# A change to a kernel

A Trainium2 kernel in raw Bass. Each change is traced through the code before it is run; then its result is given, and at the end why.

## The inputs

From the reference program:

~~~python
kernel_name = 'mk_early_fusion_d2_tok_img256_r4_ecc6dc'
~~~

The reference program's inputs, by name, type and shape:

~~~text
x: float32 [8, 1, 1024, 64]
txt: float32 [8, 32, 64]
L0_tok_d_gamma_batched: float32 [1024, 1024]
L0_tok_Wq: float32 [64, 64]
L0_tok_bq: float32 [64]
L0_tok_Wk: float32 [64, 64]
L0_tok_bk: float32 [64]
L0_tok_Wv: float32 [64, 64]
L0_tok_bv: float32 [64]
L0_tok_Wo: float32 [64, 64]
L0_tok_bo: float32 [64]
L0_tok_prelu_a: float32 []
L0_attn_qkv_w: float32 [64, 192]
L0_attn_qkv_b: float32 [192]
L0_attn_proj_w: float32 [64, 64]
L0_attn_proj_b: float32 [64]
L0_attn_rpb_table: float32 [127, 8]
L0_ffn_gate_w: float32 [64, 16]
L0_ffn_gate_b: float32 [16]
L0_ffn_w1: float32 [16, 64, 128]
L0_ffn_b1: float32 [16, 128]
L0_ffn_w2: float32 [16, 128, 64]
L0_ffn_b2: float32 [16, 64]
L0_ffn_gamma: float32 [64]
L0_ffn_beta: float32 [64]
L1_attn_Wq: float32 [64, 64]
L1_attn_Wkv: float32 [128, 64]
L1_attn_Wproj: float32 [64, 64]
L1_attn_bproj: float32 [64]
L1_ffn_ln1_w: float32 [64]
L1_ffn_ln2_w: float32 [64]
L1_ffn_wq: float32 [64, 64]
L1_ffn_wk: float32 [32, 64]
L1_ffn_wv: float32 [32, 64]
L1_ffn_wo: float32 [64, 64]
L1_ffn_router_w: float32 [8, 64]
L1_ffn_w1: float32 [8, 170, 64]
L1_ffn_w2: float32 [8, 64, 170]
L1_ffn_w3: float32 [8, 170, 64]
~~~

## The kernel

This version passes the check below. Parts that the changes do not touch are left out, as marked.

~~~python
from contextlib import ExitStack
import numpy as np
import concourse.bass as bass
from concourse import mybir
F32 = mybir.dt.float32
BF16 = mybir.dt.bfloat16
U32 = mybir.dt.uint32
ALU = mybir.AluOpType
ACT = mybir.ActivationFunctionType
AX = mybir.AxisListType
P = 128
B = 8
TX = 1024
TT = 32
N = TX + TT
C = 64
NT = 9
FULL = 8
NPAD = NT * P
# ... lines 20 to 24 left out
class Names:
    def __init__(self, nc, ctx, const, stage):
        self.nc, self.ctx, self.const, self.stage = nc, ctx, const, stage
        self.side = ("left", "right")[const["building"] % 2]
    def sb(self, name, shape, dt=F32):
        return self.ctx.enter_context(self.nc.sbuf_tensor(f"{self.stage}_{name}", shape, dt, side=self.side))
    def sems(self, *names):
        held, made = self.const["held"][self.const["building"]]
        new = [held.enter_context(self.nc.semaphore(f"{self.stage}_{n}")) for n in names]
        made.extend(new)
        return new
    def pool_dma(self, const, n):
        return [const["ctx"].enter_context(self.nc.semaphore(f"{self.stage}_pool_dma{i}")) for i in range(n)]
def enter(eng, const, who):
    no, done = const["no"], const["done"]
# ... lines 40 to 54 left out
    no = const["no"]
# ... lines 56 to 60 left out
    numbers = sorted(sem.num for sem in const["held"][no - 2][1])
# ... lines 62 to 71 left out
    no = const["no"]
    fetch = const["fetch"].pop(no + 1, None)
# ... lines 74 to 83 left out
    fetch = const["fetch"].pop(const["no"], None)
    if fetch is not None:
        fetch(sp)
def rows(t):
    return P if t < FULL else TT
def apart(eng, const):
    eng.sem_inc(const["passed"], 1)
def build_constants(nc, const):
    with ExitStack() as ctx:
        zeroed, made = (const["ctx"].enter_context(nc.semaphore(n)) for n in ("cst_zeroed", "cst_made"))
# ... lines 94 to 103 left out
def at_least(eng, sem, value):
    if not isinstance(value, int) or value > 0:
        eng.wait_ge(sem, value)
def by_two(eng, step):
    step(0, 0, True, False)
    for it in range(0, (B - 2) // 2):
        for u in range(2):
            step(it * 2 + (1 + u), (1 + u) % 2, False, False)
    step(B - 1, (B - 1) % 2, False, True)
def two_ahead(eng, step):
    for it in range(0, (B - 2) // 2):
# ... lines 115 to 118 left out
def arrived(eng, sems, b, par, n=1):
    eng.wait_ge(sems[par], (b // 2 + 1) * 16 * n if isinstance(b, int) else (b - par) * 8 * n + 16 * n)
def token_mix(nc, a, const, ps, h_out):
# ... lines 122 to 125 left out
    ACC, SIDE = (2, 3), (5, 6, 7)
    QK_BANK, V_BANK = (7, 5, 6, 7), 5
    with ExitStack() as ctx:
        nm = Names(nc, ctx, const, "mix")
# ... lines 130 to 134 left out
        wf = nm.sb("wf", [P, V0 + C])
        wr = nm.sb("wr", [P, V0 + C])
        wA = nm.sb("wA", [P, V0 + C], BF16)
        wB = nm.sb("wB", [P, V0 + C], BF16)
        wC = nm.sb("wC", [P, V0 + C], BF16)
# ... lines 140 to 145 left out
        xs = nm.sb("xs", [P, nt, 4, C], BF16)
        x1 = nm.sb("x1", [P, TX], BF16)
        x2 = nm.sb("x2", [P, TX], BF16)
# ... lines 149 to 161 left out
        res = nm.sb("res", [P, nt, C])
# ... lines 163 to 166 left out
        S = dict(zip(names, nm.sems(*names)))
# ... lines 168 to 172 left out
        def beside(b, par, first, last, n, end_parts, front_parts):
# ... lines 174 to 176 left out
            for at, part in front_parts:
# ... lines 178 to 183 stand in the diff
            enter(sp, const, "sp")
            sp.dma_start(wvT[:, :], a["L0_tok_WvT2"]).then_inc(S["w_in"], 16)
            sp.dma_start(wo[:, :], a["L0_tok_Wo"]).then_inc(S["w_in"], 16)
            sp.dma_start(bvb[:, :], a["L0_tok_bv_cols"]).then_inc(S["w_in"], 16)
            for r in range(2):
                half = slice(r * C, (r + 1) * C)
                sp.dma_start(wf[half, 0:V0], a["L0_tok_wqqkk"]).then_inc(S["w_in"], 16)
# ... lines 191 to 194 left out
            def load(b, par):
                sp.dma_start(x[:, par, :, :], a["x"][bass.ds(b, 1), 0].rearrange("b (t p) c -> p (b t) c", p=P))\
                    .then_inc(x_in[par], 16)
# ... lines 198 to 202 left out
            def store(b):
                sp.wait_ge(S["res_made"], b + 1)
                sp.dma_start(h_img[bass.ds(b, 1), 0:TX, :].rearrange("b (t p) c -> p (b t) c", p=P), res[:, :, :])\
                    .then_inc(S["stored"], 16)
# ... lines 207 to 223 left out
            def front(b, par):
                pool.wait_ge(S["hi_made"], b + 1)
                pool.tensor_tensor(xrest[:, :, :], x[:, par, :, :], xs[:, :, 0, :], ALU.subtract).then_inc(S["rest_made"], 1)
                pool.wait_ge(S["mid_made"], b + 1)
                pool.tensor_tensor(xs[:, :, 2, :], xrest[:, :, :], xs[:, :, 1, :], ALU.subtract).then_inc(S["low_made"], 1)
# ... lines 229 to 293 left out
            def step(b, par, first, last):
                for n in range(NS):
                    scores(b, par, n + 2, last)
                    if n % 2:
                        weigh(b, par, n // 2)
                    beside(b, par, first, last, n, end_parts, front_parts)
# ... lines 300 to 336 left out
                def mid(i):
                    act.wait_ge(S["qrest_made"], b * 4 + i + 1)
                    dst = mid2[:, i, :] if i < 2 else kB[:, par, (i % 2) * BANK:(i % 2 + 1) * BANK]
                    act.activation(dst, rest2[:, i, :], ACT.Identity).then_inc(S["qmid_made"], 1)
# ... lines 341 to 381 left out
        def _(dve):
            enter(dve, const, "dve")
            def rest(i):
                def part(b, par):
                    dve.wait_ge(S["qhi_made"], b * 4 + i + 1)
                    src = hi2[:, i, :] if i < 2 else kA[:, par, (i % 2) * BANK:(i % 2 + 1) * BANK]
                    dve.scalar_tensor_tensor(rest2[:, i, :], ps[:, QK_BANK[i], :], bqk[:, i // 2:i // 2 + 1], src, ALU.add,
                                             ALU.subtract).then_inc(S["qrest_made"], 1)
                return part
# ... lines 391 to 418 left out
            def step(b, par, first, last):
                for n in range(NS):
                    dve.wait_ge(S["s_mm"], b * NS + n + 1)
                    at_least(dve, S["pv_mm"], b * nt + n // 2 - 1)
                    dve.tensor_tensor(g[:, n % 4, :], ps[:, n % 2, :], gamT[:, n // 2, (n % 2) * BANK:(n % 2 + 1) * BANK],
                                      ALU.mult).then_inc(S["g_made"], 1)
                    beside(b, par, first, last, n, end_parts, front_parts)
# ... lines 426 to 428 left out
            dve.tensor_tensor(wr[:, :], wf[:, :], wA[:, :], ALU.subtract).then_inc(S["wr_made"], 1)
            dve.wait_ge(S["wb_made"], 1)
            dve.tensor_tensor(wC[C:P, :], wr[C:P, :], wB[C:P, :], ALU.subtract).then_inc(S["wc_made"], 1)
# ... lines 432 to 436 left out
                    .then_inc(S["gt_cp"], 1)
# ... lines 438 to 447 stand in the diff
    dve.tensor_scalar(var[:, 0:n], stats[:, 0:n, 1], LN_EPS, None, ALU.add).then_inc(var_made, 1)
    dve.wait_ge(root_made, k + 1)
    dve.reciprocal(rstd[:, 0:n], sq[:, 0:n]).then_inc(rstd_made, 1)
def heads_prep(nc, a, const, ps, h_in, qt_d, kt_d, qs_d, v_d, vt_d):
    H, D = 8, 8
    R = 64
    with ExitStack() as ctx:
        nm = Names(nc, ctx, const, "pre")
# ... lines 456 to 462 left out
        xT = nm.sb("xT", [C + 1, NPAD])
# ... lines 464 to 466 left out
        rest = nm.sb("rest", [P, 5, 2, 2 * C])
# ... lines 468 to 481 left out
        v_out = nm.sems("v_out0", "v_out1")
# ... lines 483 to 487 left out
        def parts(x, m, slot0, n, step=1):
# ... lines 489 to 500 stand in the diff
            first_loads(sp, const)
            sp.wait_ge(zeroed, 6)
            def load(b, par):
                arrived_rows(sp, b)
                src = h_b[bass.ds(b, 1), :, :]
                sp.dma_start(h[:, par, 0:FULL, :], src[:, 0:TX, :].rearrange("b (t p) c -> p (b t) c", p=P)).then_inc(h_in_s[par], 16)
                for r in (0, TT):
                    sp.dma_start(h[r:r + TT, par, FULL, :], src[:, TX:N, :].rearrange("b n c -> (b n) c")).then_inc(h_in_s[par], 16)
# ... lines 509 to 657 left out
        def _(dve):
# ... lines 659 to 695 left out
            def low(b, m):
                n = tiles(m)
                for s, (x, got, slot, has) in enumerate(((qs, 5, 5, 3), (ks, 0, 0, 2))):
                    dve.wait_ge((qmid_made, kmid_made)[s], b * NB + m + 1)
                    dve.tensor_tensor(parts(x, m, slot, 1)[:, :, 0, :],
                                      rest[:, m, s, 0:n * C].rearrange("p (a d) -> p a d", d=D),
                                      parts(x, m, has, 1)[:, :, 0, :], ALU.subtract).then_inc(low_made, 1)
            def step(b, par, first, last):
# ... lines 704 to 724 left out
                dve.wait_ge(k_out, b * 16)
                for s, x in enumerate((qT, kT)):
                    dve.tensor_copy(x[:, :, TX:N], ps[:, 2, :].bitcast(BF16)[:, s * 4 * TT:(s + 1) * 4 * TT]
# ... lines 728 to 737 stand in the diff
    stage = "cau"
    U = 4
    PPB = kt_d.shape[1]
# ... lines 741 to 743 left out
    D = 16
    DV = D + 1
    RING, MRING, QT = 4, 3, 3
# ... lines 747 to 768 left out
    with ExitStack() as ctx:
        nm = Names(nc, ctx, const, stage)
# ... lines 771 to 786 left out
        stored = nm.pool_dma(const, 2)
# ... lines 788 to 793 left out
        def ms_rows(col):
            return ms[:, :, :].rearrange("p t (s r) -> p t s r", r=P)[:, :, :, col]
        def body(eng, step):
# ... lines 797 to 804 stand in the diff
            def load(it, u):
                bi, pp = pair_of(it, u)
                if pp == 0:
                    arrived_heads(sp, (it * U + u) // PPB)
                for dst, src in ((qT[:, u, :, :], qt_d[bi, pp].rearrange("b w p n -> p (b w) n")),
# ... lines 810 to 812 left out
                    sp.dma_start(dst, src).then_inc(loads[u], 16)
            for u in range(U):
                load(0, u)
            for it in range(1, IT):
# ... lines 817 to 822 stand in the diff
            pool.memset(mask_kq[:, :], 0.0).then_inc(set_up, 1)
# ... lines 824 to 1004 left out
        def _(dve):
# ... lines 1006 to 1010 left out
            def make(k, u):
# ... lines 1012 to 1030 left out
                dve.tensor_tensor(ms_rows(RM + 2), mrest[:, :, :], ms_rows(RM + 1), ALU.subtract).then_inc(c_made, 1)
            def step(it, last):
                for u in range(U - 1 if last else U):
# ... lines 1034 to 1042 stand in the diff
    U, PPB = 4, 4
    pairs = B * PPB
    IT = pairs // U
    D = 8
    DV = D + 1
    QT, MRING, PRING = 2, 3, 4
# ... lines 1049 to 1063 left out
    with ExitStack() as ctx:
        nm = Names(nc, ctx, const, stage)
# ... lines 1066 to 1086 left out
        stored = nm.pool_dma(const, 2)
        loads = nm.sems("load0", "load1", "load2", "load3")
# ... lines 1089 to 1092 left out
        def body(eng, step):
# ... lines 1094 to 1104 stand in the diff
            first_loads(sp, const)
            def load(it, u):
                if u == 0:
                    arrived_heads(sp, it)
                bi = bass.ds(it, 1)
# ... lines 1110 to 1120 left out
            for u in range(U):
                load(0, u)
            for it in range(1, IT):
# ... lines 1124 to 1129 stand in the diff
# ... lines 1130 to 1311 left out
        def _(dve):
# ... lines 1313 to 1326 left out
            def make(k, u):
# ... lines 1328 to 1352 left out
                dve.tensor_tensor(ms_rows(2), mrest[:, :, :], ms_rows(1), ALU.subtract).then_inc(c_made, 1)
            def step(it, last):
                for u in range(U - 1 if last else U):
# ... lines 1356 to 1610 stand in the diff
MK = B * N // MN
EN = MN // 2
def moe(nc, a, const, ps, stage, relu, E, h_in, outer, h_out, gate_w, gate_b, norm_w, w1_d, b1_d, w3_d, w2_d, b2_d,
# ... lines 1614 to 1616 left out
    NW = 1 if relu else 2
    WC = NW * hidden
# ... lines 1619 to 1630 left out
    with ExitStack() as ctx:
        nm = Names(nc, ctx, const, stage)
        wf = nm.sb("wf", [P, WC])
# ... lines 1634 to 1652 left out
        x1 = nm.sb("x1", [P, 2, EN])
# ... lines 1654 to 1681 left out
        res = nm.sb("res", [P, MT, C])
# ... lines 1683 to 1688 left out
        S = dict(zip(names, nm.sems(*names)))
        h_sem = nm.sems("h_in0", "h_in1")
        block = const["block"]
        WB, SIDE, ACC = 4, 6, 7
# ... lines 1693 to 1708 left out
        def rows_of(d, k, s):
            return d[bass.ds(k * MN + s * EN, EN), :].rearrange("(t p) c -> p t c", p=P)
        def tiles_of(t, s):
            return t.rearrange("p (t s) c -> p s t c", s=2)[:, s, :, :]
# ... lines 1713 to 1718 stand in the diff
                if not relu:
                    sp.dma_start(wf[r:r + C, hidden:2 * hidden], w3_d).then_inc(S["w_in"], 16)
            if relu:
                sp.dma_start(gbias[:, :], gate_b.rearrange("(o c) -> o c", o=1).broadcast_to([P, E])).then_inc(S["vec_in"], 16)
                for i, n in enumerate(("L0_ffn_gamma", "L0_ffn_beta")):
                    sp.dma_start(gb[:, i, :], a[n].rearrange("(o c) -> o c", o=1).broadcast_to([P, C])).then_inc(S["vec_in"], 16)
# ... lines 1725 to 1731 stand in the diff
            first_loads(sp, const)
            def load(k, par):
                arrived_rows(sp, ((k + 1) * MN - 1) // N)
                for s in range(2):
                    sp.dma_start(tiles_of(h[:, par, :, :], s), rows_of(h_in, k, s)).then_inc(h_sem[par], 16)
# ... lines 1737 to 1757 left out
            def store(k):
                sp.wait_ge(S["res_made"], k + 1)
                for s in range(2):
                    sp.dma_start(rows_of(h_out, k, s), tiles_of(res[:, :, :], s)).then_inc(S["stored"], 16)
# ... lines 1762 to 1811 left out
            def step(k, par, first, last):
                for n in range(NH):
                    beside(k, par, first, last, n, end_parts, route_parts)
# ... lines 1815 to 1966 left out
        def _(dve):
# ... lines 1968 to 2129 left out
            if relu:
                dve.wait_ge(S["rows_in"], NROWS)
                for x in range(3):
# ... lines 2133 to 2136 left out
                    if x < 2:
                        dve.tensor_tensor(b2[:, (x + 1) % 2, :, :], b2[:, x % 2, :, :], b2s[:, x, :, :], ALU.subtract)\
                            .then_inc(S["b2_rest"], 1)
# ... lines 2140 to 2147 stand in the diff
    UN = 3 * EP
    HID = UN * P
    MT, EN = 8, BANK
# ... lines 2151 to 2165 left out
    with ExitStack() as ctx:
        nm = Names(nc, ctx, const, stage)
# ... lines 2168 to 2182 left out
        x1 = nm.sb("x1", [P, 2, EN])
# ... lines 2184 to 2205 left out
        res = nm.sb("res", [P, MT, C])
# ... lines 2207 to 2210 left out
        S = dict(zip(names, nm.sems(*names)))
# ... lines 2212 to 2230 left out
        def column(n):
# ... lines 2232 to 2244 stand in the diff
            first_loads(sp, const)
            def load(j, par):
                arrived_rows(sp, (j * 2 * EN + 2 * en(j) - 1) // N)
                for s in range(2):
                    sp.dma_start(tiles_of(h[:, par, :, :], j, s), rows_of(h_in, j, s)).then_inc(h_sem[par], 16)
# ... lines 2250 to 2261 left out
            def store(j):
                sp.wait_ge(S["side_read"], use_no["y_turn", j] + 1)
                for s in range(2):
                    sp.dma_start(rows_of(h_out, j, s), tiles_of(res[:, :, :], j, s)).then_inc(S["stored"], 16)
# ... lines 2266 to 2442 left out
                dve.tensor_reduce(ssum[:, 0:mt(j)], sqr[:, 0:mt(j), :], AX.X, ALU.add).then_inc(S["sum_made"], 1)
# ... lines 2444 to 2531 left out
def linear_attn(nc, a, const, ps, h_in, o_d):
    H, D = 8, 8
    DV = D + 1
    with ExitStack() as ctx:
        nm = Names(nc, ctx, const, "lin")
# ... lines 2537 to 2543 left out
        xT = nm.sb("xT", [C, N])
# ... lines 2545 to 2559 left out
        S = dict(zip(names, nm.sems(*names)))
        S.update(zip(("stored",), nm.pool_dma(const, 1)))
        h_sem = nm.sems("h_in0", "h_in1")
# ... lines 2563 to 2574 stand in the diff
            first_loads(sp, const)
            sp.wait_ge(S["zeroed"], 1)
            def load(b, par):
                arrived_rows(sp, b)
# ... lines 2579 to 2591 stand in the diff
            pool.memset(h[:, :, FULL, :], 0.0).then_inc(S["zeroed"], 1)
            pool.memset(va[:, :, C:C + 1], 1.0).then_inc(S["ones_set"], 1)
            tidy(pool, const)
            for b in range(0, B):
                pool.wait_ge(S["o_cp"], b * 3 + 3)
                pool.dma_start(o_d[bass.ds(b, 1), 0].rearrange("b r n -> (b r) n"), o[:, :]).then_inc(S["stored"], 16)
# ... lines 2598 to 2676 left out
        def _(dve):
# ... lines 2678 to 2729 left out
                    .then_inc(S["cb_made"], 1)
# ... lines 2731 to 2738 stand in the diff
    HR = HQ + HK
    with ExitStack() as ctx:
        nm = Names(nc, ctx, const, "cpr")
# ... lines 2742 to 2753 left out
        xT = nm.sb("xT", [C, NPAD])
# ... lines 2755 to 2773 left out
        S = dict(zip(names, nm.sems(*names)))
        S["v_out"], *u_out = nm.pool_dma(const, 3)
        h_sem = nm.sems("h_in0", "h_in1")
        qk_out = nm.sems("qk_out0", "qk_out1")
# ... lines 2778 to 2780 left out
        TILES = [(0, 4), (4, 8), (8, 9)]
        XT, QKV, TURN = 0, 2, 5
# ... lines 2783 to 2786 left out
        def copied(n):
            b, c = divmod(n, NTURN)
            e = TURNS[c][2]
            return S[f"{e}_cp"], b * len(by_engine[e]) + by_engine[e].index(c) + 1
# ... lines 2791 to 2802 stand in the diff
            first_loads(sp, const)
            sp.wait_ge(S["zeroed"], 5)
            def load(b, par):
                arrived_rows(sp, b)
                bi = bass.ds(b, 1)
                sp.dma_start(h[:, par, 0:FULL, :], h_b[bi, 0:TX, :].rearrange("b (t p) c -> p (b t) c", p=P)).then_inc(h_sem[par], 16)
                for r in (0, TT):
                    sp.dma_start(h[r:r + TT, par, FULL, :], h_b[bi, TX:N, :].rearrange("b n c -> (b n) c")).then_inc(h_sem[par], 16)
            def step(b, par, more):
                bi = bass.ds(b, 1)
# ... lines 2813 to 2965 left out
        def _(dve):
# ... lines 2967 to 3061 left out
            measure(1, 1)
# ... lines 3063 to 3072 stand in the diff
    f = np.outer(np.arange(n, dtype=np.float32), inv)
# ... lines 3074 to 3090 left out
    rest = np.zeros((rows_, experts_, C), np.float32)
# ... lines 3092 to 3126 left out
def program(nc, a, out):
    with ExitStack() as ctx:
        ps = ctx.enter_context(nc.psum_tensor("ps", [P, 8, BANK], F32))
        const = {
            "eye": ctx.enter_context(nc.sbuf_tensor("eye", [P, P], F32)),
            "eye16": ctx.enter_context(nc.sbuf_tensor("eye16", [P, P], BF16)),
            "ctx": ctx,
# ... lines 3134 to 3140 stand in the diff
        hid = [dram(f"hidden_{i}", [B * N, C]) for i in range(5)]
# ... lines 3142 to 3146 left out
        o_d = dram("o_d", [B, 2, 8 * 9, N])
# ... lines 3148 to 3155 left out
        stages = (
            token_mix(nc, a, const, ps, hid[0]),
            heads_prep(nc, a, const, ps, hid[0], qt_d, kt_d, qs_d, v_d, vt_d),
            attend_heads(nc, a, const, ps, qt_d, kt_d, qs_d, v_d, vt_d, o_d, a["corner"]),
            project(nc, a, const, ps, "prj", 8, 8, o_d, a["L0_attn_proj_w"], a["L0_attn_proj_b"], hid[0], hid[1]),
            moe(nc, a, const, ps, "mo0", True, 16, hid[1], None, hid[2], a["L0_ffn_gate_w"], a["L0_ffn_gate_b"], None,
# ... lines 3162 to 3178 left out
        for no in range(len(stages)):
            if no > 0:
                next(stages[no - 1], None)
# ... lines 3182 to 3188 stand in the diff
        for no in range(len(stages) - 2, len(stages)):
            const["held"][no][0].close()
# ... lines 3191 to 3204 left out
~~~

## The check

Each version is built for the chip and then run in the instruction-level simulator with its race detector on. The run must end, and the outputs must be finite and agree with the reference within bounds. A version can fail by a data race, a semaphore race, a deadlock, NaN or inf, wrong values, a read of memory that it has not written, or a refusal by the build. The simulator fills memory that was never written with NaN and refuses most reads of bytes that still belong to an earlier tile.

## Change 1, to the kernel above

~~~diff
--- before.py
+++ after.py
@@ -178,6 +178,11 @@
                 if at == n and not last:
                     part(b + 1, 1 - par)
         NW = 16 * 12
+        def ready(sp, b):
+            sp.wait_ge(S["stored"], 16 * (b + 1))
+            if b == 0:
+                sp.wait_ge(S["txt_out"], 16)
+        const["ready_of"][const["building"]] = ready
         yield None
         @block.sync
         def _(sp):
@@ -438,10 +443,6 @@
             dve.wait_ge(S["gt_cp"], NS)
             by_two(dve, step)
             activate(B - 1, (B - 1) % 2)
-        def ready(sp, b):
-            sp.wait_ge(S["stored"], 16 * (b + 1))
-            if b == 0:
-                sp.wait_ge(S["txt_out"], 16)
         yield ready
 def ln_scale(dve, stats, var, rstd, sq, sems, k, n):
     var_made, root_made, rstd_made = sems
@@ -489,12 +490,17 @@
             t = x[:, 2 * m:2 * m + tiles(m), :].rearrange("p t (h r) -> p (t h) r", r=R)
             t = t[:, :, (1 + slot0) * D:7 * D].rearrange("p a (s d) -> p a s d", d=D)
             return t[:, :, 0:(n - 1) * step + 1:step, :]
+        arrived_rows = const["ready_of"][const["building"] - 1]
+        def ready(sp, b):
+            for x in (q_out, k_out, vt_out, qs_out):
+                sp.wait_ge(x, 16 * (b + 1))
+            sp.wait_ge(v_out[b % 2], 64 * (b // 2 + 1))
+        const["ready_of"][const["building"]] = ready
         def fetch(sp):
             sp.dma_start(w[0:C, :], a["L0_attn_qkv_w"]).then_inc(w_in, 16)
             sp.dma_start(w[C:C + 1, :], a["L0_attn_qkv_b"].rearrange("(o c) -> o c", o=1)).then_inc(w_in, 16)
             sp.dma_start(t126[:, :], a["L0_attn_rpb_table"][126:127, :].broadcast_to([P, H])).then_inc(t_in, 16)
         yield fetch
-        arrived_rows = const["ready"]
         @block.sync
         def _(sp):
             enter(sp, const, "sp")
@@ -728,10 +734,6 @@
                                     .rearrange("p (u n) -> p u n", u=4)).then_inc(tail_cp, 1)
             norm(0, 0)
             by_two(dve, step)
-        def ready(sp, b):
-            for x in (q_out, k_out, vt_out, qs_out):
-                sp.wait_ge(x, 16 * (b + 1))
-            sp.wait_ge(v_out[b % 2], 64 * (b // 2 + 1))
         yield ready
 MASKED = -1e30
 def attend_causal(nc, a, const, ps, qt_d, kt_d, v_d, vt_d, o_d):
@@ -797,8 +799,12 @@
             for it in range(0, IT - 1):
                 step(it, False)
             step(IT - 1, True)
+        arrived_heads = const["ready_of"][const["building"] - 1]
+        def ready(sp, b):
+            for x in stored:
+                sp.wait_ge(x, 32 * PPB * (b + 1))
+        const["ready_of"][const["building"]] = ready
         yield None
-        arrived_heads = const["ready"]
         @block.sync
         def _(sp):
             enter(sp, const, "sp")
@@ -817,6 +823,7 @@
                 for u in range(U):
                     sp.wait_ge(pv_mm, (it * U + u + 1 - U) * NG)
                     load(it, u)
+            ahead(sp, const)
         @block.gpsimd
         def _(pool):
             enter(pool, const, "pool")
@@ -1034,9 +1041,6 @@
                     make(it * U + u + 1, (u + 1) % U)
             make(0, 0)
             body(dve, step)
-        def ready(sp, b):
-            for x in stored:
-                sp.wait_ge(x, 32 * PPB * (b + 1))
         yield ready
 def attend_heads(nc, a, const, ps, qt_d, kt_d, qs_d, v_d, vt_d, o_d, corner):
     stage = "att"
@@ -1094,11 +1098,15 @@
             for it in range(0, IT - 1):
                 step(it, False)
             step(IT - 1, True)
+        arrived_heads = const["ready_of"][const["building"] - 1]
+        def ready(sp, b):
+            for x in stored:
+                sp.wait_ge(x, 32 * PPB * (b + 1))
+        const["ready_of"][const["building"]] = ready
         def fetch(sp):
             sp.dma_start(t126[:, :], a["L0_attn_rpb_table"][126:127, :].broadcast_to([P, 8])).then_inc(t_in, 16)
             sp.dma_start(craw[:, :, :], corner).then_inc(t_in, 16)
         yield fetch
-        arrived_heads = const["ready"]
         @block.sync
         def _(sp):
             enter(sp, const, "sp")
@@ -1124,6 +1132,7 @@
                 for u in range(U):
                     sp.wait_ge(pv_mm, (it * U + u + 1 - U) * NG)
                     load(it, u)
+            ahead(sp, const)
         @block.gpsimd
         def _(pool):
             enter(pool, const, "pool")
@@ -1356,255 +1365,196 @@
                     make(it * U + u + 1, (u + 1) % U)
             make(0, 0)
             body(dve, step)
-        def ready(sp, b):
-            for x in stored:
-                sp.wait_ge(x, 32 * PPB * (b + 1))
         yield ready
 def project(nc, a, const, ps, stage, heads, D, o_d, w_in_d, bias_d, res_d, h_out, least=None):
     NO = o_d.shape[1]
     DV = D + 1
     HR = heads * DV
+    KW = C if bias_d is None else C + 1
     with ExitStack() as ctx:
         nm = Names(nc, ctx, const, stage)
         o = nm.sb("o", [HR, 2, NO, N])
-        den = nm.sb("den", [P, NT, heads])
-        osum = nm.sb("osum", [HR, 2, N])
-        rden = nm.sb("rden", [P, NT, heads])
-        att = nm.sb("att", [P, NT, C])
-        arest = nm.sb("arest", [P, NT, C])
-        xs = nm.sb("xs", [P, 2, NT, 4, C], BF16)
-        x1 = nm.sb("x1", [P, NPAD], BF16)
-        x2 = nm.sb("x2", [P, NPAD], BF16)
-        wf = nm.sb("wf", [P, C])
-        wr = nm.sb("wr", [P, C])
-        wA = nm.sb("wA", [P, C], BF16)
-        wB = nm.sb("wB", [P, C], BF16)
-        wC = nm.sb("wC", [P, C], BF16)
-        bias = nm.sb("bias", [P, C])
+        osum = nm.sb("osum", [HR, 2, N]) if NO == 2 else None
+        den = nm.sb("den", [P, 2, NT, heads])
+        rden = nm.sb("rden", [P, 2, NT, heads])
+        att = nm.sb("att", [P, 2, NT, C])
+        xT = nm.sb("xT", [P, 2, N])
+        w = nm.sb("w", [P, C])
         res = nm.sb("res", [P, 2, NT, C])
-        resb = nm.sb("resb", [P, NT, C])
-        hn = nm.sb("hn", [P, NT, C])
-        names = ("w_in", "wa_made", "wr_made", "wb_made", "wc_made", "tail_set", "sum_made", "ot_mm", "den_made",
-                 "rden_made", "att_made", "hi_made", "rest_made", "mid_made", "low_made", "xt_mm", "xt_cp", "resb_made",
-                 "y_mm", "hn_made", "stored")
-        S = dict(zip(names, nm.sems(*names)))
+        hn = nm.sb("hn", [P, 2, NT, C])
+        S = dict(zip(("w_in", "one_set", "sum_made", "ot_mm", "den_made", "rden_made", "att_made", "xt_mm", "xt_cp", "y_mm",
+                      "hn_made"),
+                     nm.sems("w_in", "one_set", "sum_made", "ot_mm", "den_made", "rden_made", "att_made", "xt_mm", "xt_cp",
+                             "y_mm", "hn_made")))
         o_in = nm.sems("o_in0", "o_in1")
         res_in = nm.sems("res_in0", "res_in1")
-        tail_in = nm.sems("tail_in0", "tail_in1")
+        stored = nm.sems("stored0", "stored1")
         block = const["block"]
+        XT, TAIL = 4, 256
         SPAN = [(0, 7), (7, 8), (8, 9)]
         res_b = res_d.rearrange("(b n) c -> b n c", n=N)
         out_b = h_out.rearrange("(b n) c -> b n c", n=N)
-        NW = 16 * (3 if bias_d is not None else 2)
+        parts = ((0, C), (C, HR)) if HR % 8 else ((0, HR),)
+        arrived_heads = const["ready_of"][const["building"] - 1]
+        def load(sp, b, par):
+            arrived_heads(sp, b)
+            if NO == 2:
+                at_least(sp, S["sum_made"], b - 1)
+            else:
+                at_least(sp, S["ot_mm"], b - 1)
+            for r0, r1 in parts:
+                sp.dma_start(o[r0:r1, par, :, :], o_d[bass.ds(b, 1), :, r0:r1, :].rearrange("b e r n -> r (b e) n"))\
+                    .then_inc(o_in[par], 16)
+        def load_rows(sp, b, par):
+            bi = bass.ds(b, 1)
+            at_least(sp, S["hn_made"], (b - 1) * 2)
+            sp.dma_start(res[:, par, 0:FULL, :], res_b[bi, 0:TX, :].rearrange("b (t p) c -> p (b t) c", p=P)).then_inc(res_in[par], 16)
+            sp.dma_start(res[0:TT, par, FULL, :], res_b[bi, TX:N, :].rearrange("b n c -> (b n) c")).then_inc(res_in[par], 16)
         def fetch(sp):
-            for r in (0, C):
-                sp.dma_start(wf[r:r + C, :], w_in_d).then_inc(S["w_in"], 16)
+            load(sp, 0, 0)
+            sp.dma_start(w[0:C, :], w_in_d).then_inc(S["w_in"], 16)
             if bias_d is not None:
-                sp.dma_start(bias[:, :], bias_d.rearrange("(o c) -> o c", o=1).broadcast_to([P, C])).then_inc(S["w_in"], 16)
+                sp.dma_start(w[C:KW, :], bias_d.rearrange("(o c) -> o c", o=1)).then_inc(S["w_in"], 16)
+            load_rows(sp, 0, 0)
+            load(sp, 1, 1)
+            load_rows(sp, 1, 1)
+        def ready(sp, b):
+            if b > 0:
+                sp.wait_ge(stored[1 - b % 2], 32 * ((b - 1) // 2 + 1))
+            sp.wait_ge(stored[b % 2], 32 * (b // 2 + 1))
+        const["ready_of"][const["building"]] = ready
         yield fetch
-        arrived_heads = const["ready"]
         @block.sync
         def _(sp):
             enter(sp, const, "sp")
             first_loads(sp, const)
-            sp.wait_ge(S["tail_set"], 3)
-            def load(b, par):
-                arrived_heads(sp, b)
-                at_least(sp, S["sum_made"], b - 1)
-                sp.dma_start(o[:, par, :, :], o_d[bass.ds(b, 1)].rearrange("b e r n -> r (b e) n")).then_inc(o_in[par], 16)
-            def load_rows(b, par):
-                bi = bass.ds(b, 1)
-                at_least(sp, S["hn_made"], (b - 1) * 2)
-                sp.dma_start(res[:, par, 0:FULL, :], res_b[bi, 0:TX, :].rearrange("b (t p) c -> p (b t) c", p=P)).then_inc(res_in[par], 16)
-                sp.dma_start(res[0:TT, par, FULL, :], res_b[bi, TX:N, :].rearrange("b n c -> (b n) c")).then_inc(tail_in[par], 16)
-            def store(b):
+            def store(b, par):
                 bi = bass.ds(b, 1)
                 sp.wait_ge(S["hn_made"], b * 2 + 2)
-                sp.dma_start(out_b[bi, 0:TX, :].rearrange("b (t p) c -> p (b t) c", p=P), hn[:, 0:FULL, :]).then_inc(S["stored"], 16)
-                sp.dma_start(out_b[bi, TX:N, :].rearrange("b n c -> (b n) c"), hn[0:TT, FULL, :]).then_inc(S["stored"], 16)
-            for b in range(2):
-                load(b, b)
-                load_rows(b, b)
-            load(2, 0)
-            for it in range(0, (B - 4) // 2):
-                for u in range(2):
-                    b = it * 2 + u
-                    load(b + 3, 1 - u)
-                    store(b)
-                    load_rows(b + 2, u)
-            load(B - 1, 1)
-            for b in range(B - 4, B):
+                sp.dma_start(out_b[bi, 0:TX, :].rearrange("b (t p) c -> p (b t) c", p=P), hn[:, par, 0:FULL, :]).then_inc(stored[par], 16)
+                sp.dma_start(out_b[bi, TX:N, :].rearrange("b n c -> (b n) c"), hn[0:TT, par, FULL, :]).then_inc(stored[par], 16)
+            load(sp, 2, 0)
+            for b in range(B):
+                if b + 3 < B:
+                    load(sp, b + 3, (b + 1) % 2)
                 if b == B - 1:
                     ahead(sp, const)
-                store(b)
+                store(b, b % 2)
                 if b + 2 < B:
-                    load_rows(b + 2, b % 2)
+                    load_rows(sp, b + 2, b % 2)
         @block.gpsimd
         def _(pool):
             enter(pool, const, "pool")
-            pool.memset(att[:, FULL, :], 0.0).then_inc(S["tail_set"], 1)
-            for par in range(2):
-                pool.memset(res[:, par, FULL, :], 0.0).then_inc(S["tail_set"], 1)
-            def rest(b, par):
-                pool.wait_ge(S["hi_made"], b + 1)
-                at_least(pool, S["low_made"], b)
-                pool.tensor_tensor(arest[:, :, :], att[:, :, :], xs[:, par, :, 0, :], ALU.subtract).then_inc(S["rest_made"], 1)
-            def low(b, par):
-                pool.wait_ge(S["mid_made"], b + 1)
-                pool.tensor_tensor(xs[:, par, :, 2, :], arest[:, :, :], xs[:, par, :, 1, :], ALU.subtract).then_inc(S["low_made"], 1)
-            def back(b, par):
-                if bias_d is not None:
-                    arrived(pool, res_in, b, par)
-                    arrived(pool, tail_in, b, par)
-                    at_least(pool, S["hn_made"], b * 2)
-                    pool.tensor_tensor(resb[:, :, :], res[:, par, :, :], bias[:, :].unsqueeze(1).broadcast_to([P, NT, C]),
-                                       ALU.add).then_inc(S["resb_made"], 1)
-            def step(b, par, first, last):
-                rest(b, par)
-                if not first:
-                    back(b - 1, 1 - par)
-                low(b, par)
+            if bias_d is not None:
+                pool.memset(xT[C:KW, :, :], 1.0).then_inc(S["one_set"], 1)
+                pool.wait_ge(S["one_set"], 1)
+            def add_parts(b, par):
+                arrived(pool, o_in, b, par, len(parts))
+                at_least(pool, S["ot_mm"], b - 1)
+                at_least(pool, S["sum_made"], b)
+                pool.tensor_tensor(osum[:, par, :], o[:, par, 0, :], o[:, par, 1, :], ALU.add).then_inc(S["sum_made"], 1)
+            if NO == 2:
+                add_parts(0, 0)
             tidy(pool, const)
-            pool.wait_ge(S["w_in"], NW)
-            pool.wait_ge(S["tail_set"], 3)
-            by_two(pool, step)
-            back(B - 1, (B - 1) % 2)
-            pool.wait_ge(S["low_made"], B)
-            if bias_d is not None:
-                pool.wait_ge(S["resb_made"], B)
+            if NO == 2:
+                for b in range(1, B):
+                    add_parts(b, b % 2)
+                pool.wait_ge(S["sum_made"], B)
         @block.tensor
         def _(pe):
             enter(pe, const, "pe")
             def front(b, par):
-                pe.wait_ge(S["sum_made"], b + 1)
-                at_least(pe, S["att_made"], b * 3)
+                if NO == 2:
+                    pe.wait_ge(S["sum_made"], b + 1)
+                else:
+                    arrived(pe, o_in, b, par, len(parts))
+                at_least(pe, S["att_made"], (b - 1) * 3)
                 for t in range(NT):
-                    mm = pe.transpose(ps[0:rows(t), t // 7, (t % 7) * HR:(t % 7 + 1) * HR],
-                                      osum[:, par, t * P:t * P + rows(t)], const["eye"][0:HR, 0:HR])
+                    src = osum[:, par, t * P:t * P + rows(t)] if NO == 2 else o[:, par, 0, t * P:t * P + rows(t)]
+                    mm = pe.transpose(ps[0:rows(t), 2 * par + t // 7, (t % 7) * HR:(t % 7 + 1) * HR], src,
+                                      const["eye"][0:HR, 0:HR])
                 mm.then_inc(S["ot_mm"], 1)
-            def stacks(b, par):
-                pe.wait_ge(S["low_made"], b + 1)
+            def turn(b, par):
                 at_least(pe, S["xt_cp"], b * 3)
-                for s in range(2):
-                    for t in range(FULL):
-                        mm = pe.transpose(ps[:, 2 + s, :].bitcast(BF16)[:, t * P:(t + 1) * P],
-                                          xs[:, par, t, 2 * s:2 * s + 2, :].rearrange("p s c -> p (s c)"), const["eye16"][:, :])
-                    mm.then_inc(S["xt_mm"], 1)
-                for s in range(2):
-                    mm = pe.transpose(ps[:, 4, :].bitcast(BF16)[:, s * P:(s + 1) * P],
-                                      xs[:, par, FULL, 2 * s:2 * s + 2, :].rearrange("p s c -> p (s c)"), const["eye16"][:, :])
-                mm.then_inc(S["xt_mm"], 1)
+                for t in range(NT):
+                    if t in (0, 7, 8):
+                        pe.wait_ge(S["att_made"], b * 3 + (0, 7, 8).index(t) + 1)
+                    mm = pe.transpose(ps[0:C, XT + t // 4, (t % 4) * P:(t % 4) * P + rows(t)], att[0:rows(t), par, t, :],
+                                      const["eye"][0:rows(t), 0:rows(t)])
+                    if t % 4 == 3 or t == NT - 1:
+                        mm.then_inc(S["xt_mm"], 1)
             def back(b, par):
-                pe.wait_ge(S["xt_cp"], b * 3 + 3)
                 at_least(pe, S["hn_made"], b * 2)
                 for t in range(NT):
-                    for i, (x, w) in enumerate(((x1, wA), (x1, wB), (x2, wC))):
-                        mm = pe.matmul(ps[:, 5 + t // 8, (t % 8) * C:(t % 8 + 1) * C], x[:, t * P:(t + 1) * P], w[:, :],
-                                       start=i == 0, stop=i == 2)
-                mm.then_inc(S["y_mm"], 1)
-            def step(b, par, first, last):
-                if not first:
-                    stacks(b - 1, 1 - par)
-                if not last:
-                    front(b + 1, 1 - par)
-                if not first:
-                    back(b - 1, 1 - par)
-            pe.wait_ge(S["wc_made"], 2)
+                    if t % 4 == 0:
+                        pe.wait_ge(S["xt_cp"], b * 3 + t // 4 + 1)
+                    bank, col = (7, t * C) if t < FULL else (2 * par + 1, TAIL)
+                    mm = pe.matmul(ps[0:rows(t), bank, col:col + C], xT[0:KW, par, t * P:t * P + rows(t)], w[0:KW, :],
+                                   start=True, stop=True)
+                    if t >= FULL - 1:
+                        mm.then_inc(S["y_mm"], 1)
+            pe.wait_ge(S["w_in"], 16 * (1 if bias_d is None else 2))
+            if bias_d is not None:
+                pe.wait_ge(S["one_set"], 1)
             front(0, 0)
-            by_two(pe, step)
-            stacks(B - 1, (B - 1) % 2)
+            for b in range(B):
+                if b + 1 < B:
+                    front(b + 1, (b + 1) % 2)
+                turn(b, b % 2)
+                if b > 0:
+                    back(b - 1, (b - 1) % 2)
             back(B - 1, (B - 1) % 2)
         @block.scalar
         def _(act):
             enter(act, const, "act")
-            def hi(b, par):
-                act.wait_ge(S["att_made"], b * 3 + 3)
-                at_least(act, S["xt_mm"], (b - 1) * 3)
-                act.activation(xs[:, par, :, 0:4:3, :], att[:, :, :].unsqueeze(2).broadcast_to([P, NT, 2, C]), ACT.Identity)\
-                    .then_inc(S["hi_made"], 1)
-            def mid(b, par):
-                act.wait_ge(S["rest_made"], b + 1)
-                act.activation(xs[:, par, :, 1, :], arest[:, :, :], ACT.Identity).then_inc(S["mid_made"], 1)
-            def back(b, par):
-                at_least(act, S["y_mm"], b)
-                for s, x in enumerate((x1, x2)):
-                    act.wait_ge(S["xt_mm"], b * 3 + s + 1)
-                    act.activation(x[:, 0:TX], ps[:, 2 + s, :].bitcast(BF16), ACT.Identity).then_inc(S["xt_cp"], 1)
-                act.wait_ge(S["xt_mm"], b * 3 + 3)
-                act.activation(x1[:, TX:NPAD], ps[:, 4, :].bitcast(BF16)[:, 0:P], ACT.Identity)
-                act.activation(x2[:, TX:NPAD], ps[:, 4, :].bitcast(BF16)[:, P:2 * P], ACT.Identity).then_inc(S["xt_cp"], 1)
-            def step(b, par, first, last):
-                hi(b, par)
-                if not first:
-                    back(b - 1, 1 - par)
-                mid(b, par)
-            act.wait_ge(S["w_in"], NW)
-            act.activation(wA[:, :], wf[:, :], ACT.Identity).then_inc(S["wa_made"], 1)
-            act.activation(wC[0:C, :], wf[0:C, :], ACT.Identity).then_inc(S["wc_made"], 1)
-            act.wait_ge(S["wr_made"], 1)
-            act.activation(wB[:, :], wr[:, :], ACT.Identity).then_inc(S["wb_made"], 1)
-            act.wait_ge(S["tail_set"], 3)
-            by_two(act, step)
-            back(B - 1, (B - 1) % 2)
+            for b in range(B):
+                par = b % 2
+                at_least(act, S["y_mm"], (b - 1) * 2)
+                for c in range(3):
+                    n = min(4 * P, N - 4 * c * P)
+                    act.wait_ge(S["xt_mm"], b * 3 + c + 1)
+                    act.activation(xT[0:C, par, 4 * c * P:4 * c * P + n], ps[0:C, XT + c, 0:n], ACT.Identity).then_inc(S["xt_cp"], 1)
         @block.vector
         def _(dve):
             enter(dve, const, "dve")
-            def add_parts(b, par):
-                arrived(dve, o_in, b, par)
-                at_least(dve, S["ot_mm"], b - 1)
-                if NO == 2:
-                    dve.tensor_tensor(osum[:, par, :], o[:, par, 0, :], o[:, par, 1, :], ALU.add).then_inc(S["sum_made"], 1)
-                else:
-                    dve.tensor_copy(osum[:, par, :], o[:, par, 0, :]).then_inc(S["sum_made"], 1)
             def front(b, par):
                 dve.wait_ge(S["ot_mm"], b + 1)
+                at_least(dve, S["xt_mm"], (b - 1) * 3)
+                gots = [ps[0:rows(t0), 2 * par + t0 // 7, (t0 % 7) * HR:(t0 % 7 + t1 - t0) * HR].rearrange("p (a d) -> p a d", d=DV)
+                        for t0, t1 in SPAN]
+                srcs = [got[:, :, D] for got in gots]
+                if least is not None:
+                    for i, (t0, t1) in enumerate(SPAN):
+                        safe = den[0:rows(t0), par, t0:t1, :].rearrange("p t h -> p (t h)")
+                        dve.tensor_scalar(safe, srcs[i], least, None, ALU.max).then_inc(S["den_made"], 1)
+                        srcs[i] = safe
+                for i, (t0, t1) in enumerate(SPAN):
+                    if least is not None:
+                        dve.wait_ge(S["den_made"], b * 3 + i + 1)
+                    dve.reciprocal(rden[0:rows(t0), par, t0:t1, :].rearrange("p t h -> p (t h)"), srcs[i]).then_inc(S["rden_made"], 1)
                 for i, (t0, t1) in enumerate(SPAN):
                     n = rows(t0)
-                    got = ps[0:n, t0 // 7, (t0 % 7) * HR:(t0 % 7 + t1 - t0) * HR].rearrange("p (a d) -> p a d", d=DV)
-                    src = got[:, :, D]
-                    if least is not None:
-                        src = den[0:n, t0:t1, :].rearrange("p t h -> p (t h)")
-                        dve.tensor_scalar(src, got[:, :, D], least, None, ALU.max).then_inc(S["den_made"], 1)
-                        dve.wait_ge(S["den_made"], b * 3 + i + 1)
-                    dve.reciprocal(rden[0:n, t0:t1, :].rearrange("p t h -> p (t h)"), src).then_inc(S["rden_made"], 1)
-                at_least(dve, S["rest_made"], b)
-                for i, (t0, t1) in enumerate(SPAN):
-                    n = rows(t0)
-                    got = ps[0:n, t0 // 7, (t0 % 7) * HR:(t0 % 7 + t1 - t0) * HR].rearrange("p (a d) -> p a d", d=DV)
                     dve.wait_ge(S["rden_made"], b * 3 + i + 1)
-                    dve.tensor_tensor(att[0:n, t0:t1, :].rearrange("p t (h d) -> p (t h) d", d=D), got[:, :, 0:D],
-                                      rden[0:n, t0:t1, :].rearrange("p t h -> p (t h)").unsqueeze(2)
+                    dve.tensor_tensor(att[0:n, par, t0:t1, :].rearrange("p t (h d) -> p (t h) d", d=D), gots[i][:, :, 0:D],
+                                      rden[0:n, par, t0:t1, :].rearrange("p t h -> p (t h)").unsqueeze(2)
                                       .broadcast_to([n, (t1 - t0) * heads, D]), ALU.mult).then_inc(S["att_made"], 1)
             def back(b, par):
-                dve.wait_ge(S["y_mm"], b + 1)
-                if bias_d is not None:
-                    dve.wait_ge(S["resb_made"], b + 1)
-                    more = resb[:, :, :]
-                else:
-                    arrived(dve, res_in, b, par)
-                    arrived(dve, tail_in, b, par)
-                    more = res[:, par, :, :]
-                at_least(dve, S["stored"], b * 32)
-                dve.tensor_tensor(hn[:, 0:FULL, :], ps[:, 5, :].rearrange("p (t c) -> p t c", c=C), more[:, 0:FULL, :],
+                arrived(dve, res_in, b, par, 2)
+                if b >= 2:
+                    dve.wait_ge(stored[par], 32 * (b // 2))
+                dve.wait_ge(S["y_mm"], b * 2 + 1)
+                dve.tensor_tensor(hn[:, par, 0:FULL, :], ps[:, 7, :].rearrange("p (t c) -> p t c", c=C), res[:, par, 0:FULL, :],
                                   ALU.add).then_inc(S["hn_made"], 1)
-                dve.tensor_tensor(hn[0:TT, FULL, :], ps[0:TT, 6, 0:C], more[0:TT, FULL, :], ALU.add).then_inc(S["hn_made"], 1)
-            def step(b, par, first, last):
-                if not last:
-                    add_parts(b + 1, 1 - par)
-                    front(b + 1, 1 - par)
-                if not first:
-                    back(b - 1, 1 - par)
-            dve.wait_ge(S["wa_made"], 1)
-            dve.tensor_tensor(wr[:, :], wf[:, :], wA[:, :], ALU.subtract).then_inc(S["wr_made"], 1)
-            dve.wait_ge(S["wb_made"], 1)
-            dve.tensor_tensor(wC[C:P, :], wr[C:P, :], wB[C:P, :], ALU.subtract).then_inc(S["wc_made"], 1)
-            dve.wait_ge(S["tail_set"], 3)
-            add_parts(0, 0)
+                dve.wait_ge(S["y_mm"], b * 2 + 2)
+                dve.tensor_tensor(hn[0:TT, par, FULL, :], ps[0:TT, 2 * par + 1, TAIL:TAIL + C], res[0:TT, par, FULL, :], ALU.add)\
+                    .then_inc(S["hn_made"], 1)
             front(0, 0)
-            by_two(dve, step)
+            for b in range(B):
+                if b + 1 < B:
+                    front(b + 1, (b + 1) % 2)
+                if b > 0:
+                    back(b - 1, (b - 1) % 2)
             back(B - 1, (B - 1) % 2)
-        def ready(sp, b):
-            sp.wait_ge(S["stored"], 32 * (b + 1))
         yield ready
 MT = 6
 MN = MT * P
@@ -1713,6 +1663,10 @@
         NVEC = 16 * (3 if relu else 1)
         NROWS = 16 * (1 + (1 if hidden % P else 0) + (7 if relu else 0))
         NEND = 16 * (2 if relu else 4)
+        arrived_rows = const["ready_of"][const["building"] - 1]
+        def ready(sp, b):
+            sp.wait_ge(S["stored"], 32 * (((b + 1) * N - 1) // MN + 1))
+        const["ready_of"][const["building"]] = ready
         def fetch(sp):
             for r in (0, C):
                 sp.dma_start(wf[r:r + C, 0:hidden], w1_d).then_inc(S["w_in"], 16)
@@ -1725,7 +1679,6 @@
             else:
                 sp.dma_start(nw[:, :], norm_w.rearrange("(o c) -> o c", o=1).broadcast_to([P, C])).then_inc(S["vec_in"], 16)
         yield fetch
-        arrived_rows = const["ready"]
         @block.sync
         def _(sp):
             enter(sp, const, "sp")
@@ -2140,8 +2093,6 @@
             steps(dve, step)
             for _, part in end_parts:
                 part(MK - 1, (MK - 1) % 2)
-        def ready(sp, b):
-            sp.wait_ge(S["stored"], 32 * (((b + 1) * N - 1) // MN + 1))
         yield ready
 def expert_units(nc, a, const, ps, stage, h_in, outer, h_out, gate_w, norm_w, w1_d, w3_d, w2_d, sel_d):
     E, EP, E3 = 8, 4, 24
@@ -2232,13 +2183,13 @@
             q, i = divmod(n % UN, 3)
             return ((2 * q + i) if i < 2 else E + q) * P
         NROWS = 16
+        arrived_rows = const["ready_of"][const["building"] - 1]
         def fetch(sp):
             for r in (0, C):
                 sp.dma_start(w13[r:r + C, 0, :], w1_d).then_inc(S["w_in"], 16)
                 sp.dma_start(w13[r:r + C, 1, :], w3_d).then_inc(S["w_in"], 16)
             sp.dma_start(nw[:, :], norm_w.rearrange("(o c) -> o c", o=1).broadcast_to([P, C])).then_inc(S["vec_in"], 16)
         yield fetch
-        arrived_rows = const["ready"]
         @block.sync
         def _(sp):
             enter(sp, const, "sp")
@@ -2563,12 +2514,15 @@
         block = const["block"]
         h_b = h_in.rearrange("(b n) c -> b n c", n=N)
         TILES = [(0, 4), (4, 8), (8, 9)]
+        arrived_rows = const["ready_of"][const["building"] - 1]
+        def ready(sp, b):
+            sp.wait_ge(S["stored"], 16 * (b + 1))
+        const["ready_of"][const["building"]] = ready
         def fetch(sp):
             sp.dma_start(wq[:, :], a["L1_attn_WqT"]).then_inc(S["w_in"], 16)
             sp.dma_start(wkv[:, :], a["L1_attn_WkvT"]).then_inc(S["w_in"], 16)
             sp.dma_start(block_of[:, :, :], a["block_of"]).then_inc(S["w_in"], 16)
         yield fetch
-        arrived_rows = const["ready"]
         @block.sync
         def _(sp):
             enter(sp, const, "sp")
@@ -2579,13 +2533,14 @@
                 bi = bass.ds(b, 1)
                 sp.dma_start(h[:, par, 0:FULL, :], h_b[bi, 0:TX, :].rearrange("b (t p) c -> p (b t) c", p=P)).then_inc(h_sem[par], 16)
                 sp.dma_start(h[0:TT, par, FULL, :], h_b[bi, TX:N, :].rearrange("b n c -> (b n) c")).then_inc(h_sem[par], 16)
-            def step(b, par, ahead):
-                if ahead:
+            def step(b, par, more):
+                if more:
                     sp.wait_ge(S["xn_made"], (b + 1) * NT)
                     load(b + 2, par)
             load(0, 0)
             load(1, 1)
             two_ahead(sp, step)
+            ahead(sp, const)
         @block.gpsimd
         def _(pool):
             enter(pool, const, "pool")
@@ -2731,8 +2686,6 @@
             measure(0, 0)
             norm(0, 0)
             by_two(dve, step)
-        def ready(sp, b):
-            sp.wait_ge(S["stored"], 16 * (b + 1))
         yield ready
 def causal_prep(nc, a, const, ps, h_in, u_d, qt_d, kt_d, v_d, vt_d):
     HQ, HK, D = 4, 2, 16
@@ -2791,12 +2744,17 @@
         def slots(x, slot0, n, step=1):
             t = x[:, :, :, :].rearrange("p t h r -> p (t h) r")[:, :, slot0 * D:6 * D]
             return t.rearrange("p a (s d) -> p a s d", d=D)[:, :, 0:(n - 1) * step + 1:step, :]
+        arrived_rows = const["ready_of"][const["building"] - 1]
+        def ready(sp, b):
+            sp.wait_ge(qk_out[b % 2], 32 * (b // 2 + 1))
+            sp.wait_ge(S["v_out"], 48 * (b + 1))
+            sp.wait_ge(u_out[b % 2], 32 * (b // 2 + 1))
+        const["ready_of"][const["building"]] = ready
         def fetch(sp):
             for dst, src in ((w[:, :], a["L1_ffn_wqkvT"]), (nw[:, :], a["L1_ffn_ln1_w"].rearrange("(c o) -> c o", o=1)),
                              (cos[:, :, :], a["rope_cos"]), (sin[:, :, :], a["rope_sin"])):
                 sp.dma_start(dst, src).then_inc(S["w_in"], 16)
         yield fetch
-        arrived_rows = const["ready"]
         @block.sync
         def _(sp):
             enter(sp, const, "sp")
@@ -3063,10 +3021,6 @@
             norm1(1, 1)
             for b in range(B):
                 step(b, b % 2, b == 0, b == B - 1)
-        def ready(sp, b):
-            sp.wait_ge(qk_out[b % 2], 32 * (b // 2 + 1))
-            sp.wait_ge(S["v_out"], 48 * (b + 1))
-            sp.wait_ge(u_out[b % 2], 32 * (b // 2 + 1))
         yield ready
 def _rope(n, d):
     inv = 1.0 / 10000.0 ** (np.arange(0, d, 2, dtype=np.float32) / d)
@@ -3134,7 +3088,7 @@
             "passed": ctx.enter_context(nc.semaphore("passed")),
             "tidied": ctx.enter_context(nc.semaphore("tidied")),
             "done": {x: ctx.enter_context(nc.semaphore(f"done_{x}")) for x in ENGINES},
-            "held": {}, "fetch": {}, "ready": None, "building": 0, "no": 0,
+            "held": {}, "fetch": {}, "ready_of": {}, "building": 0, "no": 0,
         }
         def dram(name, shape, dt=F32):
             return nc.dram_tensor(name, shape, dt, kind="Internal").ap()
@@ -3182,7 +3136,7 @@
             if no + 1 < len(stages):
                 build(no + 1)
             const["no"] = no
-            const["ready"] = next(stages[no])
+            next(stages[no])
             if no > 1:
                 const["held"][no - 2][0].close()
         next(stages[-1], None)
~~~

### Trace

1. The hunks, in the diff's order.
 - token_mix, heads_prep, attend_causal, attend_heads, moe, linear_attn, causal_prep: `ready` moves ahead of the first `yield` into `const["ready_of"]`. Consumers read `ready_of[building - 1]`, as expert_units now does.
 - attend_causal, attend_heads, linear_attn: `ahead(sp, const)` ends the SP program. In linear_attn the parameter `ahead` becomes `more`.
 - project: rewritten with fp32 operands and buffers `o`, `osum`, `den`, `rden`, `att`, `xT`, `w`, `res`, `hn`. PSUM banks 0-3 hold the first transposes, 4-6 the second, 7 the output, and the output tail sits at column 256 of bank `2 * par + 1`. Semaphores `stored0/1` and `one_set` are new. Loads of batches 0 and 1 move into `fetch`.
 - program: the `ready` entry becomes `ready_of`, and the result of `next(stages[no])` is dropped.

2. Is every `ready_of` key filled before it is read? `build(no + 1)` runs a stage to its first yield, and each producer writes its entry before that yield. Project reads its predecessor's entry in its own build, one build later. expert_units registers none, and no printed line reads one for it. The closures use semaphores created earlier in the same generator. The lookup closes.

3. Does the early fetch wait on anything that cannot arrive? Project's `fetch` begins `load(sp, 0, 0)`, so SP waits for the attention outputs of batch 0. In the attention stages `ahead` follows the last `load(it, u)`, so no attention input is queued behind that wait. In linear_attn it follows `two_ahead(sp, step)`. `at_least(..., b - 1)` gives -1 and 0 for batches 0 and 1, hence no wait, and `(b - 1) * 2` likewise. Thus nothing in the fetch waits on project's own engines. The inner lines of `ahead` are left out; it already served other stages. In linear_attn the call stands outside `step`, so `ahead` there names the function.

4. Do the input counts match? For 72 rows `HR % 8` is 0, so one DMA per batch. For 68 rows there are two, `(0, 64)` and `(64, 68)`, and `arrived(..., len(parts))` asks for 32 per use. Batch 2 into slot 0 waits for `sum_made >= 1`, or `ot_mm >= 1` with one part, so batch 0 has been consumed. Batch 7 waits for 6, which means batch 5, the previous user of slot 1, is finished. `res_in` gets 32 per batch and `arrived(..., 2)` asks 32, 64, 96, 128. Reloading row slot `b % 2` follows `hn_made >= (b + 1) * 2`.

5. Who writes the weights and the ones row? With a bias, `w_in` reaches 32 and PE waits 32; without one it waits 16. `xT[C:KW]` is partition 64, set by Pool and waited through `one_set`. ACT writes partitions 0-63 only. N is 1056, so chunk 2 has `min(512, 1056 - 1024) = 32` columns, and the tail matmul reads exactly columns 1024-1055. No unwritten read appears.

6. Are the two-slot SBUF buffers reused safely? DVE writes `att` for b after `xt_mm >= (b - 1) * 3`, which covers batch b-2. ACT writes `xT` after `y_mm >= (b - 1) * 2`, also covering b-2. Pool writes `osum` after `ot_mm >= b - 1`. DVE writes `hn` for b after `stored[par] >= 32 * (b // 2)`: for b=2 that is 32, both stores of batch 0. `ready` checks both parities, and each parity's stores are serial. These close.

7. Banks 4-7. `turn(b)` waits `xt_cp >= b * 3`, so ACT has finished reading 4, 5 and 6 for b-1. `back(b)` waits `hn_made >= b * 2`, so DVE has finished bank 7. `y_mm` rises at t=7 and t=8, twice a batch, matching `b * 2 + 1` and `b * 2 + 2`. These banks close.

8. Banks 0-3: can PE write one while DVE reads it? For the first transposes, `front(b)` waits `att_made >= (b - 1) * 3`, so batch b-2 has left banks `2 * par` and `2 * par + 1`. The columns reach at most 7 * 72 = 504. Tiles 7 and 8 take columns 0-143 of the odd bank, and the tail takes 256-319. The bytes are disjoint, and neither group accumulates over several matmuls, so clearing `has_written` does no harm to values.

9. Bank sharing needs more than disjoint bytes. The Trainium skill's PSUM page says a TensorE write and a VectorE read of one bank and 32-partition quadrant collide even at disjoint columns, and that the guard must be by bank and quadrant. So: is the tail matmul of batch b ordered against DVE's reads of batch b+2, which uses the same parity?
 PE's order in iteration 1 is `front(2)`, `turn(1)`, `back(0)`. `back(0)` writes bank 1, columns 256-319, partitions 0-31. Its waits are `xt_cp >= 1, 2, 3`, with no effective `hn_made` wait. `turn(1)` before it waited for `att_made` up to 6, meaning batches 0 and 1.
 DVE's order is `front(0)`, then `front(1)` in iteration 0, then `front(2)` and `back(0)` in iteration 1. `front(2)` needs `ot_mm >= 3`, which PE's `front(2)` supplied before `turn(1)`, and `xt_mm >= 3`, which is `turn(0)`. It then reads bank 1, partitions 0-127 for tile 7 and 0-31 for tile 8, in the reciprocals (or the `least` step) and the multiplications. Nothing makes these wait for `back(0)`: `y_mm` is waited only in the later `back(0)` on DVE. Nothing makes PE wait for `att_made` of batch 2 before `back(0)`.

10. The middle trip. PE iteration 4 runs `front(5)`, `turn(4)`, `back(3)`, whose tail goes to bank 3. The latest DVE milestones required are `att_made >= 15` and `hn_made >= 6`, that is batches 0-4 and `back(2)`. DVE's next work after `back(2)` is `front(5)`, which reads bank 3. So the wait admits the write just when DVE can enter those reads. The last such pair is `back(5)` against `front(7)`; `back(6)` and `back(7)` have no later front. Main matmuls to bank 7 come first and delay the tail, but delay is not an order.

11. The reverse pair: DVE's tail read of batch b against PE's `front(b + 4)`. PE's `back(b + 1)` waits `hn_made >= (b + 1) * 2` before that, so this one is ordered.

12. SBUF space: `o` 16896, `osum` 8448, `xT` 8448, `att`, `res` and `hn` 4608 each, plus small ones, while `xs`, `x1`, `x2` and other buffers go. No space concern arises. Pool reads SBUF only, and the new operands start at partition 0 or 64, or at a matching slice.

13. Weighing: table, counters, slots and fetch all close. The open place is the tail matmul in bank `2 * par + 1`, unordered against DVE reading the same bank and quadrant for two batches later. A detector working by bank flags it on any schedule; one working by bytes or by actual overlap could let it through. The forecast is a PSUM bank conflict, with that doubt kept.

Verdict before the run: it fails with a data race (chance of passing: 42 in 100).

### Result

The version failed with a data race.

~~~text
PsumBankConflict: PSUM bank conflict (core 0): PE WRITE(ps) and the earlier DVE READ(ps) both use PSUM bank 1, partitions 0-31, and nothing orders them: the earlier instruction is DVE instruction #2181 and engine PE is only synchronized with DVE instructions through #2175.
Prior Instruction I-23282 : DVE TensorTensor wait:S[prj_rden_made]>=9 out=[dt.float32@prj_att_set+512:[[1152, 32], [1, 64]]] in=[dt.float32@ps_set+584:[[4096, 32], [9, 8], [1, 8]], dt.float32@prj_rden_set+64:[[144, 32], [1, 8], [0, 8]]] op=AluOpType.mult  update:S[prj_att_made]++1
Current Instruction I-22957 :  PE Matmult wait:S[prj_xt_cp]>=3 out=[dt.float32@ps_set+768:[[4096, 32], [1, 64]]] in=[dt.float32@prj_w_set:[[64, 65], [1, 64]], dt.float32@prj_xT_set+1024:[[2112, 65], [1, 32]]] start_tensor_calc=True stop_tensor_calc=True tile_size=(128, 32) tile_position=(0, 0)  update:S[prj_y_mm]++1
~~~

## Trying a fix

Step 9 found it: the PE write at `ps` +768 is bank 1, column 256, batch 0's tail; the DVE read at +584, `rden_made` 9, is batch 2's tile 8. PE must wait for `att_made` of batch b+2 before the tail matmul of `back(b)`.

~~~diff
--- before.py
+++ after.py
@@ -1489,4 +1489,6 @@
                     if t % 4 == 0:
                         pe.wait_ge(S["xt_cp"], b * 3 + t // 4 + 1)
+                    if t == FULL:
+                        pe.wait_ge(S["att_made"], min(b + 3, B) * 3)
                     bank, col = (7, t * C) if t < FULL else (2 * par + 1, TAIL)
                     mm = pe.matmul(ps[0:rows(t), bank, col:col + C], xT[0:KW, par, t * P:t * P + rows(t)], w[0:KW, :],
~~~

For batch 0 the tail now waits for `att_made >= 9`, the increment of the very read in the message; `min` caps the last batches at 24. No cycle appears: DVE runs `front(b + 2)` before `back(b)`, and that front needs only PE's earlier `front(b + 2)` and `turn(b)`. Step 11 orders the reverse pair. The remaining doubt is a fault hidden in later stages, above all the early fetches behind `ahead`, whose lines are left out. Chance of passing: 77 in 100.

The patched version failed with a data race.

~~~text
RaceCondition: Single-core race (core 0)
WRITE(cpr_qs) without proper synchronization with prior op READ(lin_o) that updates lin_pool_dma0 to 128, but this WRITE only waited on lin_pool_dma0 >= 112 since its last clear or decrement (256 increments before that are not counted). The prior op is SDMA packets on SWDGE queue 0 (qPoolDynamic) engines 0,1,2,3,4,5,6,7,8,9,10,11,12,13,14 (#135 on engine 0).
Prior Instruction I-28599 :  PL DMACopy wait:S[lin_o_cp]>=24 out=[dt.float32@l_d_set+532224:[[1056, 72], [1, 1056]]] in=[dt.float32@lin_o_set:[[1056, 72], [1, 1056]]] queue=qPoolDynamic mode=Copy oob_is_err=True cce_op=AluOpType.bypass single_packet=False ant_dge_precooked=False  update:S[lin_pool_dma0]+=16
Current Instruction I-30819 :  PL Memset out=[dt.bfloat16@cpr_qs_set:[[4608, 128], [1, 4608]]] mode=Const constant=0  update:S[cpr_zeroed]++1
~~~

### A second try, on top of the first

The bank conflict of the first try is gone; a second fault now shows. The prior operation is Pool's eighth store, which reads `lin_o` and brings `lin_pool_dma0` to 128. The current one is Pool's memset of `cpr_qs` on those bytes, and Pool knows only 112: seven stores, likely through its last `o_cp` wait. The old project made Pool wait for `low_made`, which followed DVE's copy of the last `o` load, and SP issues that load only after `ready(sp, 7)` saw 128. The rewrite gives Pool no such wait when `NO` is not 2, as is likely here. A wait for `ot_mm` at `B` restores the link: PE's last front follows `o_in` of batch 7. With `NO` equal to 2, `add_parts` already waits for `o_in`.

~~~diff
--- before.py
+++ after.py
@@ -1461,4 +1461,6 @@
                     add_parts(b, b % 2)
                 pool.wait_ge(S["sum_made"], B)
+            else:
+                pool.wait_ge(S["ot_mm"], B)
         @block.tensor
         def _(pe):
~~~

`ot_mm` rises once a batch, so it ends at 8, which is `B`; Pool then leaves the project only after SP has seen 128, and the memset follows the store's read. Pool has no later work in that project with one part, so no engine there waits on it and no cycle arises. The risk left is another missing link in the rest of the causal stages or the last project, which this run did not reach. Chance of passing: 77 in 100.

The patched version passed the check.

The patched version passes, so the check accepts both orders, though it was not run on a chip. Both faults are cured. The tail wait holds PE until DVE ends `front(b + 2)`, or `front(7)` for the last two batches. The passing `else` bears out the guess that `NO` is not 2, since that line runs only then. The line of the stage list that builds this project is left out, but the offset 532224 in the message is 7 * 72 * 1056, so each batch of `l_d` holds one part. Pool could instead wait for 128 on `S["stored"]` at the end of `linear_attn`. That alternative was not run.

## Why change 1 failed

Two accesses by TensorE and VectorE to one bank and quadrant need an order even where their bytes are disjoint. The skill's PSUM page says so; on a chip the two can raise `PSUM_COLLISION` and give the read wrong data when they overlap in time. Before the change the tail had bank 6 (`5 + t // 8`), which the first transposes did not use.

The second rule concerns SBUF reused by a later stage: an engine may overwrite the source of a DMA only once it knows, by itself or through a chain of waits, that the DMA has finished reading it. The skill's DMA page takes the full count of the completion semaphore as that proof. Issuing the store from the same engine is not enough, and neither is a count that stops one store short. Before the change, Pool in `project` took part in every batch, whichever `NO` was, and so inherited SP's wait. The rewrite left it no work in any batch when `NO` is not 2.

The trace in hindsight. Step 9 decided the first failure. Step 13's doubt, that a detector "working by bytes or by actual overlap could let it through", is settled: the check goes by bank and partition range and asks for an order. The further pairs of step 10, such as `back(3)` against `front(5)`, get the same wait.

Step 13's list, "table, counters, slots and fetch all close", leaves out what a later stage inherits. Step 6 checked the slots inside `project` only. The trace does not ask what Pool still knows of the stage before once its work with one part is gone, and the second failure lay there. Step 3 rests partly on `ahead`, whose inner lines are left out; the patched version keeps those calls and its run ends.

To carry over. When a change places a second matmul output in spare columns of a PSUM bank another engine also uses, look for an order by bank and 32-partition quadrant against that engine's accesses in every batch, earlier or later, that uses that bank; disjoint columns are not enough. When a change takes an engine's work out of a stage, look for the waits that went with it and for the later stage that relied on them.
